# A change to a kernel

A Trainium2 kernel in raw Bass. Each change is traced through the code before it is run; then its result is given, and at the end why.

## The inputs

From the reference program:

~~~python
kernel_name = 'mk_adaln_d1_jaxref_r4_cf4cc1'
~~~

The reference program's inputs, by name, type and shape:

~~~text
L0_attn_x: float32 [4, 2048, 256]
L0_attn_Wq: float32 [256, 256]
L0_attn_Wk: float32 [256, 256]
L0_attn_Wv: float32 [256, 256]
L0_attn_Wo: float32 [256, 256]
L0_ffn_norm_gamma: float32 [256]
L0_ffn_slot_norm_gamma: float32 [256]
L0_ffn_slot_embeds: float32 [8, 128, 256]
L0_ffn_w1: float32 [8, 256, 1024]
L0_ffn_b1: float32 [8, 1024]
L0_ffn_w2: float32 [8, 1024, 256]
L0_ffn_b2: float32 [8, 256]
L0_c: float32 [4, 256]
L0_wmod: float32 [256, 1536]
~~~

## The kernel

This version passes the check below. Parts that the changes do not touch are left out, as marked.

~~~python
import concourse.bass as bass
from concourse import mybir
from contextlib import ExitStack
import numpy as np
B, T, D = 4, 2048, 256
H, HD = 16, 16
P = 128
NT = T // P
NC = 4
CH = T // NC
KD = D // P
E, S, HID = 8, 128, 1024
M = E * S
JH = HID // P
PARTS = 3
PROWS = PARTS * HD
SLOTS = 6
KROWS = SLOTS * HD
BROWS = KROWS + PARTS
NMX = 3
NST = 3
LN_EPS = 1e-5
NEG = -1e30
LOWEST = -3e38
SCALE = HD ** -0.5
HG = 4
NG = H // HG
NK = NG * NC
VC = HD + 1
def steps_of_chunk(k):
    return 4 * (k % NC) + 4
STEPS = [(k, j) for k in range(NK) for j in range(steps_of_chunk(k))]
NSTEP = len(STEPS)
FIRST_STEP = [STEPS.index((k, 0)) for k in range(NK)]
LAST_STEP = [FIRST_STEP[k] + steps_of_chunk(k) - 1 for k in range(NK)]
def diagonal(s):
    k, j = STEPS[s]
    return max(j - 4 * (k % NC), -1)
UNITS = []
for _s in range(NSTEP):
    _r = max(diagonal(_s), 0)
    _n = {0: 1, 1: 1, 2: 2, 3: 4}[_r]
    UNITS += [(_s, _h, _n, CH - _r * P) for _h in range(0, HG, _n)]
SU = len(UNITS)
FIRST_UNIT = [[u[0] for u in UNITS].index(s) for s in range(NSTEP)]
LAST_UNIT = [FIRST_UNIT[s + 1] - 1 if s + 1 < NSTEP else SU - 1 for s in range(NSTEP)]
def max_units_of_chunk(k):
    c = k % NC
    for h in range(HG):
        yield k, h, "diag", 0, 0
        yield k, h, "odd", 0, 0
        yield k, h, "even", 0, 0
        for kc in range(c):
            for r in range(4):
                yield k, h, "full", r, kc
ROWS_BEHIND = 4
MAXES = []
for _k in range(NK):
    _of = list(max_units_of_chunk(_k))
    if _k:
        _of.insert(ROWS_BEHIND, (_k - 1, 0, "rows", 0, 0))
    MAXES += _of
MAXES.append((NK - 1, 0, "rows", 0, 0))
MU = len(MAXES)
ROWS_AT = [next(m for m, x in enumerate(MAXES) if x[0] == k and x[2] == "rows") for k in range(NK)]
LAST_MAX = [max(m for m, x in enumerate(MAXES) if x[0] == k and x[2] != "rows") for k in range(NK)]
FIRST_MAX = [next(m for m, x in enumerate(MAXES) if x[0] == k) for k in range(NK)]
FIRST_WITH_MAXES = 7
EARLY = FIRST_MAX[2]
def early_by(n):
    return EARLY * (n + 1 - FIRST_WITH_MAXES) // (NT - FIRST_WITH_MAXES)
def values_by(i):
    return EARLY + 2 * (i + 1) + i // 2
def max_pace():
    behind = 8
    goals = [(0, values_by(7))] + [(FIRST_UNIT[FIRST_STEP[k]], min(MU, ROWS_AT[k] + behind)) for k in range(1, NK - 1)]
    goals.append((FIRST_UNIT[FIRST_STEP[NK - 1]] - behind, MU))
    corners = [goals[0]]
    while corners[-1] != goals[-1]:
        u0, m0 = corners[-1]
        corners.append(max((x for x in goals if x[0] > u0), key=lambda x: ((x[1] - m0) / (x[0] - u0), x[0])))
    out = []
    for (u0, m0), (u1, m1) in zip(corners, corners[1:]):
        out += [m0 + -((m0 - m1) * (u - u0) // (u1 - u0)) for u in range(u0, u1)]
    return out + [MU] * (SU - len(out))
MAXES_BY = max_pace()
WEIGH_BEHIND, EVAC_BEHIND, TURN_BEHIND, GATHER_BEHIND = 3, 5, 8, 9
def after_units(last, behind):
    out = {}
    for i, u in enumerate(last):
        out.setdefault(u + behind, []).append(i)
    return out
LAST_UNIT_OF_CHUNK = [LAST_UNIT[LAST_STEP[k]] for k in range(NK)]
WEIGH_AFTER = after_units([LAST_UNIT[s | 1] for s in range(NSTEP)], WEIGH_BEHIND)
EVAC_AFTER = after_units(LAST_UNIT_OF_CHUNK, EVAC_BEHIND)
TURN_AFTER = after_units(LAST_UNIT_OF_CHUNK, TURN_BEHIND)
GATHER_AFTER = after_units(LAST_UNIT_OF_CHUNK, GATHER_BEHIND)
ESLOTS = 4
QU = 2 * NC
HIDDEN_BANK = [6, 0]
BESIDE = [("turn", 0, 0), ("turn", 0, 1), ("turn", 1, 0), ("turn", 1, 1),
          ("project", 0, 0), ("project", 0, 1), ("project", 1, 0), ("project", 1, 1),
          ("turn", 2, 0), ("turn", 2, 1), ("project", 2, 0), ("project", 2, 1),
          ("norm", 0, 0), ("norm", 0, 1), ("norm", 1, 0), ("norm", 1, 1), ("norm", 2, 0), ("norm", 2, 1)]
BESIDE_AT = [FIRST_UNIT[FIRST_STEP[NK - 1]] + i for i in
             (-7, -6, -5, -4, -2, -1, 1, 2, 12, 13, 16, 17, 21, 22, 26, 32, 40, 45)]
def bank_beside(x):
    return NST + x % NMX
PROJ_BANK = [bank_beside(BESIDE.index(("project", i // 2, i % 2))) for i in range(6)] + [6, 7]
RSETS = 5
SETS_OF_BATCH = [5, 3, 3, 3]
def set_of(b, i):
    return i % SETS_OF_BATCH[b]
def set_parked(b, i):
    before = [(d, j) for d in range(b + 1) for j in range(QU) if d < b or j <= i]
    return 32 * sum(set_of(d, j) == set_of(b, i) for d, j in before)
def adaln_block(nc, x, Wq, Wk, Wv, Wo, norm_gamma, slot_gamma, slot_embeds, w1, b1, w2, b2, cond, wmod,
                rope_cos, rope_sin, ident_in, mask_in, maskT_in, out):
    f32, bf16 = mybir.dt.float32, mybir.dt.bfloat16
    ALU, ACT, AX = mybir.AluOpType, mybir.ActivationFunctionType, mybir.AxisListType
    x1_park = nc.dram_tensor("x1_park", (B, P, NT * D), f32, kind="Internal").ap()
    q_park = nc.dram_tensor("q_parts", (PROWS, H, T), bf16, kind="Internal").ap()
    k_park = nc.dram_tensor("k_parts", (PROWS + PARTS, H, T), bf16, kind="Internal").ap()
    mod_park = nc.dram_tensor("modulation", (B, 4 * D), f32, kind="Internal").ap()
    nc.disable_value_cache = True
    ctx = ExitStack()
    with ctx:
        def sb(name, shape, dt=f32):
            return ctx.enter_context(nc.sbuf_tensor(name, shape, dt))
        def sem(name):
            return ctx.enter_context(nc.semaphore(name))
        snT = sb("snT", [P, KD, M])
        wqkT = sb("wqkT", [P, KD, 4, P])
        wvT = sb("wvT", [P, KD, D])
        woT = sb("woT", [P, KD, D])
        wogT = sb("wogT", [P, KD, D])
        modb = sb("modb", [P, 4, D])
        modcol = sb("modcol", [P, 8, B])
        ident = sb("ident", [P, P])
        identb = sb("identb", [P, P], bf16)
        maskTb = sb("maskTb", [P, HG, P], bf16)
        maskb = sb("maskb", [P, 4, P], bf16)
        zerosb = sb("zerosb", [P, P], bf16)
        ones = sb("ones", [P, P])
        gamcol = sb("gamcol", [P, KD])
        b1T = sb("b1T", [P, E * JH + KD])
        siluT = sb("siluT", [P, KD, B])
# ... lines 148 to 172 left out
        def view(r, a, n, dt=f32):
            v = r[:, a:a + n]
            return v if dt == f32 else v.bitcast(dt)
        kst = [view(R1, 8192 * i, 4096, bf16).rearrange("p (h t) -> p h t", h=HG) for i in range(2)]
        qst = [view(R1, 8192 * i + 4096, 4096, bf16).rearrange("p (h t) -> p h t", h=HG) for i in range(2)]
# ... lines 178 to 190 left out
        OT = view(R3, 0, 4096).rearrange("p (k t) -> p k t", k=KD)
# ... lines 192 to 194 left out
        L = view(R1, 0, 16384).rearrange("p (n m) -> p n m", m=M)
# ... lines 196 to 201 left out
        NR = 3
# ... lines 203 to 221 left out
        ps = ctx.enter_context(nc.psum_tensor("ps", [P, 8, 512], f32))
# ... lines 223 to 267 left out
        s_mx = sem("max_block_in_psum")
        s_mxf = sem("max_block_reduced")
# ... lines 270 to 318 left out
        s_x1r = [sem(f"x1_reloaded{c}") for c in range(NC)]
        s_cm = sem("combined_in_psum")
        s_o = sem("out_tile_ready")
        s_out = sem("out_stored")
# ... lines 323 to 325 left out
        BIAS_USES = [6, 5, 5]
        LOAD_USES = [1, 2]
        def load_group(eng, g, tokens, loaded):
            heads = slice(HG * g, HG * g + HG)
            for a, n, at in ((0, 48, 0), (48, 16, 0), (64, 32, 0)):
                eng.dma_start(qst[g % 2][a:a + n, :, tokens], q_park[at:at + n, heads, tokens]).then_inc(loaded, 16)
            for a, n, at in ((0, 48, 0), (48, 32, 16), (80, 16, 32), (96, 3, 48)):
                eng.dma_start(kst[g % 2][a:a + n, :, tokens], k_park[at:at + n, heads, tokens]).then_inc(loaded, 16)
        block = ctx.enter_context(nc.Block())
        @block.sync
        def _(sp):
            sp.dma_start(ident[:, :], ident_in).then_inc(s_w, 16)
            sp.dma_start(pc[0:B, :], cond).then_inc(s_w, 16)
            def load_x(b):
                xi = x[b].rearrange("(t p) d -> p t d", p=P)
                for c in range(NC):
                    sp.dma_start(xh[:, 4 * c:4 * c + 4, :], xi[:, 4 * c:4 * c + 4, :]).then_inc(s_x[c], 16)
# ... lines 343 to 380 left out
            for b in range(B):
                def load_bias(k):
                    g, c = divmod(k, NC)
                    sp.wait_ge(s_mxf, b * MU + (ROWS_AT[k] + 1 + NMX))
                    for h in range(HG):
                        sp.dma_start(qst[g % 2][KROWS:BROWS, h, c * CH:(c + 1) * CH],
                                     nrow[4 * PARTS * h:4 * PARTS * (h + 1), k % 3, :]).then_inc(s_bias[k % 3], 16)
                for k in range(NK):
# ... lines 389 to 392 left out
                    if k == 0:
                        sp.wait_ge(s_o, b * NT) if b else None
                        sp.dma_start(modb[:, :, :].rearrange("p n d -> p (n d)"), mod_park[b:b + 1, :].to_broadcast([P, 4 * D])
                                     ).then_inc(s_modl, 16)
# ... lines 397 to 400 left out
                def load_first(e):
                    sp.dma_start(w1s[e % NR], w1[e].rearrange("(k p) h -> p k h", p=P)).then_inc(s_ew1[e % NR], 16)
                def load_second(e):
                    sp.dma_start(w2s[e % NR], w2[e].rearrange("(j p) d -> p j d", p=P)).then_inc(s_ew2[e % NR], 16)
# ... lines 405 to 428 left out
        def _(pe):
# ... lines 430 to 446 left out
                       start=f == 0, stop=f == 1)
            for n in range(2):
                for f in range(KD):
                    last = mm(ps[0:B, 2 + n, :], siluT[:, f, :], wmod_sb[:, f, (n + 1) * 512:(n + 2) * 512],
                              start=f == 0, stop=f == 1)
            last.then_inc(s_modp, 1)
            def turn_xhat(b, c):
                pe.wait_ge(s_xh, b * NC + c + 1)
                for k in range(KD):
                    if c:
                        pe.wait_ge(s_te, b * 8 + 2 * c + k - 1)
                    for r in range(4):
                        last = tr(ps[:, 6 + k, r * P:(r + 1) * P], xh[:, 4 * c + r, k * P:(k + 1) * P], ident[:, :])
                    last.then_inc(s_tp, 1)
            def project(b, i):
                c, qk = divmod(i, 2)
                if qk == 0:
                    pe.wait_ge(s_te, b * 8 + 2 * c + 2)
                if c:
                    pe.wait_ge(s_rab, b * QU + i - 1)
                elif b and qk:
                    pe.wait_ge(s_eo, b * E)
                elif b == 0 and qk == 0:
                    pe.wait_ge(s_mrow, 1)
                for f in range(2):
                    for k in range(KD):
                        last = mm(ps[:, 2 + 2 * qk + f, :], wqkT[:, k, 2 * qk + f, :],
                                  hT[:, k, c * CH:(c + 1) * CH], start=k == 0, stop=k == 1)
                last.then_inc(s_qk, 1)
            def max_unit(b, m):
                k, h, kind, r, kc = MAXES[m]
                g, c = divmod(k, NC)
                bank = NST + m % NMX
                if m == FIRST_MAX[k]:
                    if g == 0:
                        if c == 0:
                            pe.wait_ge(s_rab, (b + 1) * QU)
                            pe.wait_ge(s_id, 1)
                        pe.wait_ge(s_ldf[c], (b + 1) * 112)
                    elif c == 0:
                        pe.wait_ge(s_ld[g % 2], (b * LOAD_USES[g % 2] + (g + 1) // 2) * 112)
                pe.wait_ge(s_mxf, b * MU + (m + 1))
                def qt(i):
                    return qst[g % 2][0:KROWS, h, i * P:(i + 1) * P]
                def kt(i, n):
                    return kst[g % 2][0:KROWS, h, i * P:(i + n) * P]
                if kind == "rows":
                    pe.wait_ge(s_nm, b * NK + (k + 1))
                    last = tr(ps[0:PARTS * HG * 4, bank, 0:P // 2].bitcast(bf16),
                              negp[:, :, :, :].rearrange("p h s t -> p (h s t)"), identb[:, :])
                elif kind == "diag":
                    mm(ps[:, bank, :], identb[:, :], maskb[:, :, :].rearrange("p r t -> p (r t)"),
                       start=True, stop=True)
                    for i in range(4):
                        last = mm(ps[:, bank, i * P:(i + 1) * P], qt(4 * c + i), kt(4 * c + i, 1),
                                  start=False, stop=True, skip_group_check=True)
                elif kind == "odd":
                    mm(ps[:, bank, 0:P], qt(4 * c + 1), kt(4 * c, 1), start=True, stop=True)
                    last = mm(ps[:, bank, P:4 * P], qt(4 * c + 3), kt(4 * c, 3), start=True, stop=True)
                elif kind == "even":
                    last = mm(ps[:, bank, 0:2 * P], qt(4 * c + 2), kt(4 * c, 2), start=True, stop=True)
                else:
                    last = mm(ps[:, bank, :], qt(4 * c + r), kt(4 * kc, 4), start=True, stop=True)
                last.then_inc(s_mx, 1)
            def combine(b, n):
                if n == 0:
                    pe.wait_ge(s_eo, b * E + E)
                    pe.wait_ge(s_ec, b * E + E)
                    if b + 1 < B:
                        pe.wait_ge(s_te, (b + 1) * 8 + 8)
                else:
                    pe.wait_ge(s_o, b * NT + n - 1)
                for e in range(E):
                    last = mm(ps[:, 6 + n % 2, 0:D + 1], EcT[:, e, n * P:(n + 1) * P], eo[:, e, :],
                              start=e == 0, stop=e == E - 1)
                last.then_inc(s_cm, 1)
            for c in range(NC):
                turn_xhat(0, c)
            for i in range(QU):
                project(0, i)
            pe.wait_ge(s_w2, 96)
            for w in (2, 3):
                for k in range(KD):
                    for r in range(2):
                        tr(ps[:, w - 2, (2 * k + r) * P:(2 * k + r + 1) * P], pw[:, w, r, k * P:(k + 1) * P], ident[:, :])
            pe.wait_ge(s_te, 8)
            tr(ps[:, 7, 0:E * JH + KD], pb1[0:E * JH + KD, :], ident[0:E * JH + KD, 0:E * JH + KD]).then_inc(s_pt, 1)
            for m in range(EARLY):
                max_unit(0, m)
            for b in range(B):
                def values(i):
                    if i >= 2:
                        pe.wait_ge(s_vf, b * 8 + i - 1)
                    elif i == 0:
                        if b:
                            pe.wait_ge(s_o, b * NT)
                        else:
                            pe.wait_ge(s_pe_, 3)
                    for r in range(2):
                        t = 2 * i + r
                        for k in range(KD):
                            last = mm(ps[:, 6 + i % 2, r * D:(r + 1) * D], hT[:, k, t * P:(t + 1) * P], wvT[:, k, :],
                                      start=k == 0, stop=k == 1)
                    last.then_inc(s_v, 1)
                def score_unit(u):
                    s, h0, n, w = UNITS[u]
                    k, j = STEPS[s]
                    g, c = divmod(k, NC)
                    if s == FIRST_STEP[k] and u == FIRST_UNIT[s]:
                        pe.wait_ge(s_bias[k % 3], (b * BIAS_USES[k % 3] + k // 3 + 1) * 64)
                    if u >= NST:
                        pe.wait_ge(s_ex, b * SU + (u + 1 - NST))
                    bank = ps[:, u % NST, :]
                    for i in range(n):
                        last = mm(bank[:, i * w:(i + 1) * w], kst[g % 2][0:BROWS, h0 + i, j * P:(j + 1) * P],
                                  qst[g % 2][0:BROWS, h0 + i, (c + 1) * CH - w:(c + 1) * CH],
                                  start=i == 0, stop=True, skip_group_check=True)
                    if diagonal(s) >= 0:
                        last = mm(bank[:, 0:n * w].rearrange("p (n w) -> p n w", n=n)[:, :, 0:P], identb[:, :],
                                  maskTb[:, 0:n, :], start=False, stop=True, skip_group_check=True)
                    last.then_inc(s_st, 1)
                def weigh(s):
                    k, j = STEPS[s]
                    g, c = divmod(k, NC)
                    w = CH - max(diagonal(s), 0) * P
                    if j == 0:
                        if k:
                            pe.wait_ge(s_ev, b * NK + k)
                        else:
                            pe.wait_ge(s_vone, b + 1)
                    pe.wait_ge(s_ex, b * SU + (LAST_UNIT[s] + 1))
                    for h in range(HG):
                        last = mm(ps[32 * h:32 * h + VC, 6, CH - w:CH], vall[:, j, HG * g + h, :], Eb[s % ESLOTS][:, h, 0:w],
                                  start=j == 0, stop=True, skip_group_check=True)
                    last.then_inc(s_pvq, 1)
                def output_transposes(k):
                    pe.wait_ge(s_ev, b * NK + (k + 1))
                    if k:
                        pe.wait_ge(s_on, b * NK + k)
                    for r in range(4):
                        last = tr(ps[:, 7, r * P:(r + 1) * P], outT[k % 2][:, r * P:(r + 1) * P], ident[:, :])
                    last.then_inc(s_ot, 1)
                m = EARLY
                for i in range(8):
                    values(i)
                    while m < values_by(i):
                        max_unit(b, m)
                        m += 1
                pe.wait_ge(s_vf, b * 8 + 8)
                if b == 0:
                    pe.wait_ge(s_sn, 1)
                    for k in range(KD):
                        for e in range(E):
                            if k and e % 4 == 0:
                                pe.wait_ge(s_pe_, 4 + e // 4)
                            last = tr(ps[:, 6 + e // 4, (e % 4) * P:(e % 4 + 1) * P], pse[:, e, k * P:(k + 1) * P], ident[:, :])
# ... lines 603 to 607 left out
                def turn_output(c, k, bank):
                    pe.wait_ge(s_on, b * NK + 3 * NC + 1 + c)
                    for r in range(4):
                        last = tr(ps[:, bank, r * P:(r + 1) * P], otok[:, 4 * c + r, k * P:(k + 1) * P], ident[:, :])
                    last.then_inc(s_otp, 1)
                def output_projection(i):
                    pe.wait_ge(s_ote, b * 8 + 2 * (i // 2) + 2)
                    for r in range(2):
                        t = 2 * i + r
                        for k in range(KD):
                            last = mm(ps[:, PROJ_BANK[i], r * D:(r + 1) * D], OT[:, k, t * P:(t + 1) * P], wogT[:, k, :],
                                      start=k == 0, stop=k == 1)
                    last.then_inc(s_pj, 1)
                def turn_norm(c, k, bank):
                    pe.wait_ge(s_nx, b * 4 + c + 1)
                    for r in range(4):
                        last = tr(ps[:, bank, r * P:(r + 1) * P], xres[:, 4 * c + r, k * P:(k + 1) * P], ident[:, :])
                    last.then_inc(s_xtp, 1)
                def beside(x):
                    if x == 0:
                        pe.wait_ge(s_mxf, (b + 1) * MU + NMX)
                        pe.wait_ge(s_wog, b + 1)
                    elif x >= NMX:
                        kind, c, i = BESIDE[x - NMX]
                        if kind == "turn":
                            pe.wait_ge(s_ote, b * 8 + 2 * c + i + 1)
                        elif kind == "project":
                            pe.wait_ge(s_x1, b * 8 + 2 * c + i + 1)
                        else:
                            pe.wait_ge(s_xte, b * 8 + 2 * c + i + 1)
                    kind, c, i = BESIDE[x]
                    if kind == "turn":
                        turn_output(c, i, bank_beside(x))
                    elif kind == "project":
                        output_projection(2 * c + i)
                    else:
                        turn_norm(c, i, bank_beside(x))
                for u in range(SU):
                    while m < MAXES_BY[u]:
                        max_unit(b, m)
                        m += 1
                    score_unit(u)
# ... lines 650 to 658 left out
                def logits(n):
                    if n % 4 == 0:
                        pe.wait_ge(s_xte, b * 8 + n // 2 + 2)
                    if n >= 2:
                        pe.wait_ge(s_Lc, b * 16 + n - 1)
                    elif n == 0:
                        pe.wait_ge(s_xte, b * 8 + 6)
                    else:
                        pe.wait_ge(s_ex, (b + 1) * SU)
                    for mh in range(2):
# ... lines 669 to 672 left out
                def turn_logits(v):
                    c, e = divmod(v, E)
                    pe.wait_ge(s_Lc, b * 16 + 4 * c + 4)
                    if v >= 2:
                        pe.wait_ge(s_ltc, b * 32 + v - 1)
                    elif v == 0:
                        pe.wait_ge(s_x1, b * 8 + 8)
                    for r in range(4):
                        last = tr(ps[:, 6 + v % 2, r * P:(r + 1) * P], L[:, 4 * c + r, e * P:(e + 1) * P], ident[:, :])
                    last.then_inc(s_lt, 1)
# ... lines 683 to 692 left out
                    logits(n)
                    if n == 6:
                        for k in range(KD):
                            turn_norm(NC - 1, k, k)
                    if n >= 4:
                        turn_logits(2 * (n - 4))
                        turn_logits(2 * (n - 4) + 1)
                for v in range(24, 32):
                    turn_logits(v)
                def broadcast(i):
                    pe.wait_ge(s_dg, b * 8 + i + 1)
                    if i >= 2:
                        pe.wait_ge(s_be, b * 8 + i - 1)
                    mm(ps[:, 4 + i % 2, :], ones[:, :], diag[:, :, :].rearrange("p r t -> p (r t)"),
                       start=True, stop=True).then_inc(s_bc, 1)
                pe.wait_ge(s_ltc, b * 32 + 32)
                broadcast(0)
                broadcast(1)
                for n in range(NT):
                    if n % 4 == 0:
                        pe.wait_ge(s_xn, b * 4 + n // 4 + 1)
                    pe.wait_ge(s_ed, b * 16 + n + 1)
                    for i in range(4):
                        k, mh = (i % 2, i // 2) if n == NT - 1 else (i // 2, i % 2)
                        last = mm(ps[:, 2 * k + mh, :], xn[:, n, k * P:(k + 1) * P], L[:, n, mh * 512:(mh + 1) * 512],
                                  start=n == 0, stop=n == NT - 1)
                        if n == NT - 1 and i == 1:
                            last.then_inc(s_slh, 1)
                    last.then_inc(s_sl, 1)
                    if 1 <= n <= 4:
                        broadcast(n + 1)
                broadcast(6)
                broadcast(7)
                pe.wait_ge(s_sT, b * 4 + 2)
                def hidden(e):
                    pe.wait_ge(s_ew1[e % NR], b * 16 * len(range(e % NR, E, NR)) + 16 * (e // NR + 1))
                    if e == 1:
                        pe.wait_ge(s_sT, b * 4 + 4)
                    if e >= 2:
                        pe.wait_ge(s_g, b * 8 + e - 1)
                    for j in range(JH):
                        for k in range(KD):
                            last = mm(ps[:, HIDDEN_BANK[e % 2] + j // 4, (j % 4) * P:(j % 4 + 1) * P],
                                      w1s[e % NR][:, k, j * P:(j + 1) * P], slotsT[:, k, e * P:(e + 1) * P],
                                      start=k == 0, stop=k == 1)
                    last.then_inc(s_h, 1)
                def expert_out(e):
                    pe.wait_ge(s_ew2[e % NR], b * 16 * len(range(e % NR, E, NR)) + 16 * (e // NR + 1))
                    pe.wait_ge(s_g, b * 8 + e + 1)
                    if e >= 2:
                        pe.wait_ge(s_eo, b * 8 + e - 1)
                    for j in range(JH):
                        last = mm(ps[:, 4 + e % 2, 0:D], hTe[e % 2][:, j, :], w2s[e % NR][:, j, :],
                                  start=j == 0, stop=j == JH - 1)
                    last.then_inc(s_y, 1)
                pe.wait_ge(s_be, b * 8 + 8)
                hidden(0)
                for e in range(E):
                    if e + 1 < E:
                        hidden(e + 1)
                    elif b + 1 < B:
                        turn_xhat(b + 1, 0)
                    expert_out(e)
                if b + 1 < B:
                    turn_xhat(b + 1, 1)
                    project(b + 1, 0)
                    turn_xhat(b + 1, 2)
                    project(b + 1, 1)
                    turn_xhat(b + 1, 3)
                    for i in range(2, QU):
                        combine(b, i - 2)
                        project(b + 1, i)
                    m = 0
                    for n in range(QU - 2, NT):
                        combine(b, n)
                        while m < early_by(n):
                            max_unit(b + 1, m)
                            m += 1
                else:
                    for n in range(NT):
                        combine(b, n)
        @block.scalar
        def _(act):
            A = nc.scalar.activation
            act.dma_start(wmod_sb, wmod.rearrange("(k p) n -> p k n", p=P)).then_inc(s_wm, 16)
            for j, src in enumerate((rope_cos, rope_sin)):
                act.dma_start(table[:, j, :], src.rearrange("(h i) t -> i h t", i=HD // 2)).then_inc(s_tab, 16)
            act.wait_ge(s_w, 32)
            A(psq[0:B, :], pc[0:B, :], ACT.Exp, scale=-1.0).then_inc(s_silu_e, 1)
            act.wait_ge(s_pt, 1)
            for w in range(2):
                for k in range(KD):
                    last = nc.scalar.copy(wqkT[:, k, 2 * w:2 * w + 2, :].rearrange("p r t -> p (r t)"),
                                          ps[:, w, k * 256:(k + 1) * 256])
            last.then_inc(s_pe_, 1)
            act.wait_ge(s_pt, 2)
            nc.scalar.copy(siluT[:, :, :].rearrange("p k b -> p (k b)"), ps[:, 4, 0:KD * B]).then_inc(s_pe_, 1)
            def modulated(b, c):
                for k in range(KD):
                    act.wait_ge(s_tp, b * 8 + 2 * c + k + 1)
                    A(hT[:, k, c * CH:(c + 1) * CH], ps[:, 6 + k, :], ACT.Identity, bias=modcol[:, k, b:b + 1],
                      scale=modcol[:, 4 + k, b:b + 1]).then_inc(s_te, 1)
            def parts(b, i):
                qk = i % 2
                act.wait_ge(s_rr, b * QU + i + 1)
                nc.scalar.copy(rope_part[set_of(b, i)][qk], rope_out[set_of(b, i)]).then_inc(s_p0, 1)
                act.wait_ge(s_r2, b * QU + i + 1)
                nc.scalar.copy(rope_part[set_of(b, i)][1 - qk], rope_out[set_of(b, i)]).then_inc(s_p1, 1)
            act.wait_ge(s_mod, 1)
            for c in range(NC):
                modulated(0, c)
            for i in range(QU):
                parts(0, i)
            act.wait_ge(s_pt, 3)
            for w, dst in ((0, wvT), (1, woT)):
                for k in range(KD):
                    nc.scalar.copy(dst[:, k, :], ps[:, w, k * 256:(k + 1) * 256])
            nc.scalar.copy(b1T[:, :], ps[:, 7, 0:E * JH + KD]).then_inc(s_pe_, 1)
            act.wait_ge(s_w3, 32)
            for e in range(E):
                last = A(psquares[:, e, :], pse[:, e, :], ACT.Square, accum_out=ssq[:, e:e + 1])
            last.then_inc(s_pss, 1)
            for b in range(B):
                for i in range(8):
                    act.wait_ge(s_v, b * 8 + i + 1)
                    nc.scalar.copy(vall[:, 2 * i:2 * i + 2, :, 0:HD],
                                   ps[:, 6 + i % 2, :].rearrange("p (t h d) -> p t h d", t=2, h=H)).then_inc(s_vf, 1)
                def evacuate(k):
                    act.wait_ge(s_pvq, b * NSTEP + (LAST_STEP[k] + 1))
                    if k >= 2:
                        act.wait_ge(s_ot, b * NK + (k - 1))
                    nc.scalar.copy(outT[k % 2], ps[:, 6, :]).then_inc(s_ev, 1)
                if b == 0:
                    for k in range(KD):
                        for n in range(2):
                            act.wait_ge(s_pt, 4 + 2 * k + n)
                            A(snT[:, k, n * 512:(n + 1) * 512], ps[:, 6 + n, :], ACT.Identity, scale=gamcol[:, k:k + 1]).then_inc(s_pe_, 1)
                for u, (s, h0, n, w) in enumerate(UNITS):
                    if u == FIRST_UNIT[s] and s >= ESLOTS:
                        act.wait_ge(s_pvq, b * NSTEP + (s + 1 - ESLOTS))
                    act.wait_ge(s_st, b * SU + (u + 1))
                    A(Eb[s % ESLOTS][:, h0:h0 + n, 0:w], ps[:, u % NST, 0:n * w].rearrange("p (n w) -> p n w", n=n),
                      ACT.Exp, scale=SCALE).then_inc(s_ex, 1)
                    if u == LAST_UNIT_OF_CHUNK[1]:
                        act.wait_ge(s_out, b * 16 * NC) if b else None
                        for i in range(QU - SETS_OF_BATCH[b], QU):
                            act.wait_ge(s_pk[set_of(b, i)], set_parked(b, i))
                        load_group(act, 1, slice(0, T), s_ld[1])
                    for g in range(2, NG):
                        if u == LAST_UNIT_OF_CHUNK[NC * (g - 1) - 1]:
                            load_group(act, g, slice(0, T), s_ld[g % 2])
# ... lines 844 to 846 left out
                def logits_tile(n):
                    act.wait_ge(s_L, b * 16 + n + 1)
                    if n % 4 == 0:
                        act.wait_ge(s_rn, b * 4 + n // 4 + 1)
                    buf = 4 - 2 * (n % 2)
                    A(L[:, n, :], ps[:, buf:buf + 2, :].rearrange("p n t -> p (n t)"), ACT.Identity, scale=rnorm[:, n:n + 1]
                      ).then_inc(s_Lc, 1)
# ... lines 854 to 859 left out
                def turned_logits(v):
                    act.wait_ge(s_lt, b * 32 + v + 1)
                    c, e = divmod(v, E)
                    nc.scalar.copy(EcT[:, e, c * CH:(c + 1) * CH], ps[:, 6 + v % 2, :]).then_inc(s_ltc, 1)
# ... lines 864 to 878 left out
                def broadcast(i):
                    act.wait_ge(s_bc, b * 8 + i + 1)
                    if i < 2:
                        dst = negMb[:, i * 512:(i + 1) * 512]
                    elif i < 6:
                        dst = negcb[:, (i - 2) * 512:(i - 1) * 512]
                    else:
                        dst = rdb[:, (i - 6) * 512:(i - 5) * 512]
                    nc.scalar.copy(dst, ps[:, 4 + i % 2, :]).then_inc(s_be, 1)
# ... lines 888 to 890 left out
                for n in range(NT):
                    if n % 3 == 2:
                        act.wait_ge(s_edg, b * 5 + n // 3 + 1)
                    else:
                        act.wait_ge(s_eds, b * 11 + n - n // 3 + 1)
                    A(L[:, n, :], L[:, n, :], ACT.Exp).then_inc(s_ed, 1)
# ... lines 897 to 909 left out
                def combine_exponential(e):
                    act.wait_ge(s_lsub, b * 8 + e + 1)
                    A(EcT[:, e, :], EcT[:, e, :], ACT.Exp).then_inc(s_ec, 1)
# ... lines 913 to 927 left out
                def store(c):
                    act.wait_ge(s_o, b * 16 + 4 * c + 4)
                    act.dma_start(ob[:, 4 * c:4 * c + 4, :], x1[:, 4 * c:4 * c + 4, :]).then_inc(s_out, 16)
                if b + 1 < B:
# ... lines 932 to 938 left out
                    for c in range(1, NC):
                        store(c)
                else:
                    for c in range(NC):
                        store(c)
        @block.gpsimd
        def _(pool):
            G = nc.gpsimd
# ... lines 947 to 950 left out
            def third_part(b, i):
                pool.wait_ge(s_p1, b * QU + i + 1)
                G.tensor_tensor(out=rope_rest[set_of(b, i)], in0=rope_out[set_of(b, i)], in1=rope_part[set_of(b, i)][1 - i % 2],
                                op=ALU.subtract).then_inc(s_p2[i % 2], 1)
            def rotate(b, i):
                pool.wait_ge(s_rab, b * QU + i + 1)
                v = rope_prod[set_of(b, i)]
                G.tensor_tensor(out=v[:, 0, :], in0=v[:, 0, :], in1=v[:, 3, :], op=ALU.subtract)
                G.tensor_tensor(out=v[:, 1, :], in0=v[:, 1, :], in1=v[:, 2, :], op=ALU.add).then_inc(s_rr, 1)
            def rope_units(b):
                for i in range(QU):
                    rotate(b, i)
                    if i and (b or i % 2):
                        third_part(b, i - 1)
                if b:
                    third_part(b, QU - 1)
            def ln1_deviation(b):
                pool.wait_ge(s_var1, b + 1)
                G.tensor_tensor(out=rstd[:, :], in0=veps[:, :], in1=neghalf[:, :], op=ALU.pow).then_inc(s_sd1, 1)
# ... lines 970 to 974 left out
            for b in range(B):
                if b:
                    pool.wait_ge(s_cm, b * NT)
                G.memset(vall[:, :, :, HD:VC], 1.0).then_inc(s_vone, 1)
                def ln2_deviation(c):
                    pool.wait_ge(s_var, b * 4 + c + 1)
                    at = slice(4 * c, 4 * c + 4)
                    G.tensor_tensor(out=rstd[:, at], in0=veps[:, at], in1=neghalf[:, at], op=ALU.pow).then_inc(s_sd, 1)
                def shifted(c):
                    pool.wait_ge(s_h0, b * 4 + c + 1)
                    v = xn[:, 4 * c:4 * c + 4, :]
                    G.tensor_tensor(out=v, in0=v, in1=modb[:, 1:2, :].to_broadcast([P, 4, D]),
                                    op=ALU.add).then_inc(s_h1, 1)
                def inverse_norm(c):
                    pool.wait_ge(s_sq, b * 4 + c + 1)
                    at = slice(4 * c, 4 * c + 4)
                    G.tensor_tensor(out=rnorm[:, at], in0=ssq[:, at], in1=neghalf[:, at], op=ALU.pow).then_inc(s_rn, 1)
# ... lines 992 to 1015 left out
        def _(dve):
            V = nc.vector
            n_own = [0]
            def link(ins):
                n_own[0] += 1
                ins.then_inc(s_dvb, 1)
                dve.wait_ge(s_dvb, n_own[0])
# ... lines 1023 to 1029 left out
            def statistics(src, c):
                for r in range(4):
                    t = 4 * c + r
                    last = V.bn_stats(stats[:, t, :], src[:, t, :])
                link(last)
                for r in range(4):
                    t = 4 * c + r
                    last = V.bn_aggr(mv[:, t, :], stats[:, t, :])
                link(last)
            def normalised(dst, src, t):
                return V.tensor_scalar(dst[:, t, :], src[:, t, :], mv[:, t, 0:1], rstd[:, t:t + 1], ALU.subtract, ALU.mult)
            def ln1_statistics(b, c):
                dve.wait_ge(s_x[c], (b + 1) * 16)
                statistics(xh, c)
                if c == NC - 1:
                    V.tensor_scalar(veps[:, :], mv[:, :, 1], LN_EPS, None, ALU.add).then_inc(s_var1, 1)
            def ln1_norm(b):
                dve.wait_ge(s_sd1, b + 1)
                for c in range(NC):
                    for r in range(4):
                        last = normalised(xh, xh, 4 * c + r)
                    last.then_inc(s_xh, 1)
            def products(b, i):
                c, qk = divmod(i, 2)
                dve.wait_ge(s_qk, b * QU + i + 1)
                if i == 1:
                    dve.wait_ge(s_tp, b * 8 + 8)
                elif i >= SETS_OF_BATCH[b]:
                    dve.wait_ge(s_pk[set_of(b, i)], set_parked(b, i - SETS_OF_BATCH[b]))
                cs = table[:, :, c * CH:(c + 1) * CH]
                v = rope_prod[set_of(b, i)]
                for f in range(2):
                    last = V.tensor_tensor(out=v[:, 2 * f:2 * f + 2, :],
                                           in0=ps[:, 2 + 2 * qk + f, :].unsqueeze(1).to_broadcast([P, 2, CH]), in1=cs, op=ALU.mult)
                last.then_inc(s_rab, 1)
            def remainder(b, i):
                dve.wait_ge(s_p0, b * QU + i + 1)
                V.tensor_tensor(out=rope_out[set_of(b, i)], in0=rope_out[set_of(b, i)], in1=rope_part[set_of(b, i)][i % 2],
                                op=ALU.subtract).then_inc(s_r2, 1)
            def third_of_k(c):
                i = 2 * c + 1
                dve.wait_ge(s_p1, i + 1)
                V.tensor_tensor(out=rope_rest[set_of(0, i)], in0=rope_out[set_of(0, i)], in1=rope_part[set_of(0, i)][0],
                                op=ALU.subtract).then_inc(s_p2[1], 1)
            def reduce_unit(b, m):
                k, h, kind, r, kc = MAXES[m]
                bank = NST + m % NMX
                if kind == "rows":
                    if k >= 3:
                        dve.wait_ge(s_bias[k % 3], (b * BIAS_USES[k % 3] + k // 3) * 64)
                    dve.wait_ge(s_mx, b * MU + (m + 1))
                    V.tensor_copy(nrow[:, k % 3, :], ps[0:PARTS * HG * 4, bank, 0:P // 2].bitcast(bf16)).then_inc(s_mxf, 1)
                    return
                of = pm[:, k % 2, h]
                dve.wait_ge(s_mx, b * MU + (m + 1))
                mx = lambda o, i: V.tensor_reduce(o, i, AX.X, ALU.max)
                if kind == "diag":
                    last = mx(of[:, :, 0], ps[:, bank, :].rearrange("p (r t) -> p r t", t=P))
                elif kind == "odd":
                    mx(of[:, 1, 1:2], ps[:, bank, 0:P])
                    last = mx(of[:, 3, 1:2], ps[:, bank, P:4 * P])
                elif kind == "even":
                    last = mx(of[:, 2, 1:2], ps[:, bank, 0:2 * P])
                else:
                    last = mx(of[:, r, 2 + kc:3 + kc], ps[:, bank, :])
                last.then_inc(s_mxf, 1)
                if m in LAST_MAX:
                    negmax(b, k)
            def negmax(b, k):
                dve.wait_ge(s_mxf, b * MU + (LAST_MAX[k] + 1 + NMX))
                V.tensor_reduce(negm[:, :, :], pm[:, k % 2, :, :, 0:2 + k % NC], AX.X, ALU.max, negate=True).then_inc(s_own_nm, 1)
                at = 4 * (b * NK + k)
                dve.wait_ge(s_own_nm, at + 1)
                V.tensor_copy(negp[:, :, 0, :], negm[:, :, :]).then_inc(s_own_nm, 1)
                dve.wait_ge(s_own_nm, at + 2)
                V.tensor_tensor(out=negr[:, :, :], in0=negm[:, :, :], in1=negp[:, :, 0, :], op=ALU.subtract).then_inc(s_own_nm, 1)
                dve.wait_ge(s_own_nm, at + 3)
                V.tensor_copy(negp[:, :, 1, :], negr[:, :, :]).then_inc(s_own_nm, 1)
                dve.wait_ge(s_own_nm, at + 4)
                V.tensor_tensor(out=negp[:, :, 2, :], in0=negr[:, :, :], in1=negp[:, :, 1, :], op=ALU.subtract).then_inc(s_nm, 1)
# ... lines 1110 to 1120 left out
            link(V.tensor_scalar(sign, gates, 0.0, 2.0, ALU.is_ge, ALU.mult))
            link(V.scalar_tensor_tensor(out=mag, in0=gates, scalar=-1.0, in1=gates, op0=ALU.mult, op1=ALU.max))
            link(V.tensor_scalar(mag, mag, 0.25, None, ALU.max))
            V.scalar_tensor_tensor(out=gates, in0=sign, scalar=-1.0, in1=mag, op0=ALU.add, op1=ALU.mult).then_inc(s_mrow, 1)
            dve.wait_ge(s_tab, 32)
            products(0, 0)
            products(0, 1)
            remainder(0, 0)
            for i in range(2, QU):
                products(0, i)
                remainder(0, i - 1)
                if i % 2:
# ... lines 1133 to 1139 left out
            for m in range(EARLY):
                reduce_unit(0, m)
            dve.wait_ge(s_w3, 32)
            dve.wait_ge(s_pe_, 3)
            V.tensor_scalar(gamcol[:, :], b1T[:, E * JH:E * JH + KD], float(D) ** 0.5, None, ALU.mult)
            dve.wait_ge(s_pss, 1)
            V.tensor_scalar(ssq[:, 0:E], ssq[:, 0:E], 1e-24, None, ALU.max).then_inc(s_psm, 1)
            dve.wait_ge(s_psd, 1)
            link(V.tensor_scalar(rnorm[:, 0:E], rnorm[:, 0:E], float(D) ** 0.5, None, ALU.mult))
# ... lines 1149 to 1152 left out
            for b in range(B):
                def gather(k):
                    g, c = divmod(k, NC)
                    if k == 0:
                        for i in range(QU - SETS_OF_BATCH[b], QU):
                            dve.wait_ge(s_pk[set_of(b, i)], set_parked(b, i))
                    dve.wait_ge(s_ot, b * NK + (k + 1))
                    src = ps[:, 7, :].rearrange("p (t h i) -> p t h i", t=4, h=HG)
                    V.reciprocal(rden[:, :, :], src[:, :, :, HD]).then_inc(s_own_rd, 1)
                    dve.wait_ge(s_own_rd, b * NK + (k + 1))
                    V.tensor_tensor(out=otok[:, 4 * c:4 * c + 4, HG * HD * g:HG * HD * (g + 1)].rearrange("p t (h d) -> p t h d", h=HG),
                                    in0=src[:, :, :, 0:HD], in1=rden[:, :, :].unsqueeze(3).to_broadcast([P, 4, HG, HD]),
                                    op=ALU.mult).then_inc(s_on, 1)
                def turned(c, k):
                    dve.wait_ge(s_otp, b * 8 + 2 * c + k + 1)
                    V.tensor_copy(OT[:, k, c * CH:(c + 1) * CH], ps[:, bank_beside(BESIDE.index(("turn", c, k))), :]
                                  ).then_inc(s_ote, 1)
                def residual(c):
                    if c == 0:
                        dve.wait_ge(s_xr, b * 16 + 16)
                    for i in (2 * c, 2 * c + 1):
                        dve.wait_ge(s_pj, b * 8 + i + 1)
                        v = xres[:, 2 * i:2 * i + 2, :].rearrange("p t d -> p (t d)")
                        V.tensor_tensor(out=v, in0=ps[:, PROJ_BANK[i], :], in1=v, op=ALU.add).then_inc(s_x1, 1)
                def ln2_statistics(c):
                    dve.wait_ge(s_x1, b * 8 + 2 * c + 2)
                    statistics(xres, c)
                    V.tensor_scalar(veps[:, 4 * c:4 * c + 4], mv[:, 4 * c:4 * c + 4, 1], LN_EPS, None, ALU.add).then_inc(s_var, 1)
                def ln2_norm(c):
                    dve.wait_ge(s_sd, b * 4 + c + 1)
                    dve.wait_ge(s_park[c], (b + 1) * 16)
                    for r in range(4):
                        last = normalised(xres, xres, 4 * c + r)
                    last.then_inc(s_nx, 1)
                    dve.wait_ge(s_ote, b * 8 + 2 * c + 2)
                    dve.wait_ge(s_nx, b * 4 + c + 1)
                    V.tensor_tensor(out=xn[:, 4 * c:4 * c + 4, :], in0=xres[:, 4 * c:4 * c + 4, :],
                                    in1=modb[:, 2:3, :].to_broadcast([P, 4, D]), op=ALU.mult).then_inc(s_h0, 1)
                def modulated(c):
                    for k in range(KD):
                        dve.wait_ge(s_xtp, b * 8 + 2 * c + k + 1)
                        V.tensor_scalar(xnT[:, k, c * CH:(c + 1) * CH], ps[:, bank_beside(BESIDE.index(("norm", c, k))), :],
                                        modcol[:, 6 + k, b:b + 1], modcol[:, 2 + k, b:b + 1], ALU.mult, ALU.add).then_inc(s_xte, 1)
                def sum_squares(c):
                    dve.wait_ge(s_h1, b * 4 + c + 1)
                    for r in range(4):
                        t = 4 * c + r
                        last = V.scalar_tensor_tensor(out=squares[c % 2][:, r, :], in0=xn[:, t, :], scalar=1.0, in1=xn[:, t, :],
                                                      op0=ALU.mult, op1=ALU.mult, accum_out=ssq[:, t:t + 1])
                    link(last)
                    V.tensor_scalar(ssq[:, 4 * c:4 * c + 4], ssq[:, 4 * c:4 * c + 4], 1e-24, None, ALU.max).then_inc(s_sq, 1)
                m = EARLY
                while m < values_by(7):
                    reduce_unit(b, m)
                    m += 1
                for u in range(SU):
                    while m < MAXES_BY[u]:
                        reduce_unit(b, m)
                        m += 1
                    for k in GATHER_AFTER.get(u, ()):
# ... lines 1213 to 1243 left out
                def slot_max(v):
                    c, e = divmod(v, E)
                    dve.wait_ge(s_ltc, b * 32 + v + 1)
                    V.tensor_reduce(maxM[:, e, c:c + 1], EcT[:, e, c * CH:(c + 1) * CH], AX.X, ALU.max).then_inc(s_lmx, 1)
                for n in range(NT):
                    dve.wait_ge(s_Lc, b * 16 + n + 1)
                    V.tensor_reduce(negc[:, n:n + 1], L[:, n, :], AX.X, ALU.max, negate=True).then_inc(s_Lm, 1)
                    if n >= 4:
                        slot_max(2 * (n - 4))
                        slot_max(2 * (n - 4) + 1)
                for v in range(24, 32):
                    slot_max(v)
                def build_diag(col, i):
                    if i:
                        dve.wait_ge(s_bc, b * 8 + i)
                    V.tensor_tensor(out=diag[:, :, :], in0=ident[:, :].unsqueeze(1).to_broadcast([P, 4, P]),
                                    in1=col.unsqueeze(2).to_broadcast([P, 4, P]), op=ALU.mult).then_inc(s_dg, 1)
                dve.wait_ge(s_lmx, b * 33 + 32)
                V.tensor_reduce(negM[:, :], maxM[:, :, :], AX.X, ALU.max, negate=True).then_inc(s_lmx, 1)
                dve.wait_ge(s_lmx, b * 33 + 33)
                build_diag(negM[:, 0:4], 0)
                build_diag(negM[:, 4:8], 1)
                dve.wait_ge(s_be, b * 8 + 2)
                for n in range(NT):
                    if n % 3 != 2:
                        V.tensor_tensor(out=L[:, n, :], in0=L[:, n, :], in1=negMb, op=ALU.add).then_inc(s_eds, 1)
                    if 1 <= n <= 4:
                        build_diag(negc[:, 4 * n - 4:4 * n], n + 1)
                    if n >= 8:
                        e = n - 8
                        if e == 0:
                            dve.wait_ge(s_be, b * 8 + 6)
                        dve.wait_ge(s_ld1, b * 16 + 2 * e + 2)
                        V.tensor_tensor(out=EcT[:, e, :], in0=EcT[:, e, :], in1=negcb, op=ALU.add).then_inc(s_lsub, 1)
                link(V.tensor_tensor(out=dsum[:, :], in0=dsum2[:, :, 0], in1=dsum2[:, :, 1], op=ALU.add))
                link(V.reciprocal(dsum[:, :], dsum[:, :]))
                build_diag(dsum[:, 0:4], 6)
                build_diag(dsum[:, 4:8], 7)
                dve.wait_ge(s_be, b * 8 + 8)
                dve.wait_ge(s_slh, b + 1)
                for mh in range(2):
                    if mh:
                        dve.wait_ge(s_sl, b * 16 + 16)
                    for k in range(KD):
                        V.scalar_tensor_tensor(out=slotsT[:, k, mh * 512:(mh + 1) * 512], in0=ps[:, 2 * k + mh, :],
                                               scalar=gamcol[:, k:k + 1], in1=rdb[:, mh * 512:(mh + 1) * 512],
                                               op0=ALU.mult, op1=ALU.mult).then_inc(s_sT, 1)
                dve.wait_ge(s_sT, b * 4 + 4)
                link(V.memset(eo[:, :, D:D + 1], 1.0))
                def expert_bias(e):
                    dve.wait_ge(s_y, b * 8 + e + 1)
                    V.tensor_tensor(out=eo[:, e, 0:D], in0=ps[:, 4 + e % 2, 0:D], in1=b2b[:, e, :], op=ALU.add).then_inc(s_eo, 1)
                dve.wait_ge(s_b2, b * 16 + 16)
                for e in range(E):
                    if b + 1 < B:
                        if e < 2:
                            ln1_statistics(b + 1, 2 * e)
                            ln1_statistics(b + 1, 2 * e + 1)
                        elif e == 4:
                            ln1_norm(b + 1)
                    expert_bias(e)
                tmp = [diag[:, 0:2, :].rearrange("p r t -> p (r t)"), diag[:, 2:4, :].rearrange("p r t -> p (r t)")]
                def out_tile(n):
                    if n % 4 == 0:
                        dve.wait_ge(s_x1r[n // 4], (b + 1) * 16)
                    dve.wait_ge(s_cm, b * 16 + n + 1)
                    bank = 6 + n % 2
                    link(V.reciprocal(rcd[:, n % 2:n % 2 + 1], ps[:, bank, D:D + 1]))
                    link(V.scalar_tensor_tensor(out=tmp[n % 2], in0=ps[:, bank, 0:D], scalar=rcd[:, n % 2:n % 2 + 1],
                                                in1=modb[:, 3, :], op0=ALU.mult, op1=ALU.mult))
                    V.tensor_tensor(out=x1[:, n, :], in0=x1[:, n, :], in1=tmp[n % 2], op=ALU.add).then_inc(s_o, 1)
                if b + 1 < B:
                    products(b + 1, 0)
                    products(b + 1, 1)
                    remainder(b + 1, 0)
                    for i in range(2, QU):
                        out_tile(i - 2)
                        remainder(b + 1, i - 1)
                        products(b + 1, i)
                    m = 0
                    for n in range(QU - 2, NT):
                        out_tile(n)
                        if n == QU - 1:
                            remainder(b + 1, QU - 1)
                        while m < early_by(n):
                            reduce_unit(b + 1, m)
                            m += 1
                else:
                    for n in range(NT):
                        out_tile(n)
_INS = ["L0_attn_x", "L0_attn_Wq", "L0_attn_Wk", "L0_attn_Wv", "L0_attn_Wo", "L0_ffn_norm_gamma",
        "L0_ffn_slot_norm_gamma", "L0_ffn_slot_embeds", "L0_ffn_w1", "L0_ffn_b1", "L0_ffn_w2", "L0_ffn_b2",
        "L0_c", "L0_wmod"]
def _constants():
    half = HD // 2
    inv_freq = (np.float32(1.0) / np.float32(10000.0) ** (np.arange(half, dtype=np.float32) / np.float32(half))).astype(np.float32)
    ang = (np.arange(T, dtype=np.float32)[None, :] * inv_freq[:, None]).astype(np.float32)
    tri = np.where(np.arange(P)[None, :] <= np.arange(P)[:, None], 0.0, NEG).astype(np.float32)
    ang = np.tile(ang, (H, 1))
    return {"rope_cos": np.cos(ang).astype(np.float32), "rope_sin": np.sin(ang).astype(np.float32),
            "ident": np.eye(P, dtype=np.float32), "mask": np.tile(tri, (1, 4)), "maskT": np.ascontiguousarray(tri.T)}
def kernel(**inputs):
    import numpy as _np
    import concourse.bacc as _bacc
    from concourse import mybir as _mybir
    from concourse.bass_utils import run_bass_kernel_spmd as _run
    nc = _bacc.Bacc("TRN2", target_bir_lowering=False, num_devices=1)
    arrays, args = {}, []
    given = {name: _np.ascontiguousarray(inputs[name]) for name in _INS}
    given.update(_constants())
    for name, a in given.items():
        arrays[f"in_{name}_dram"] = a
        args.append(nc.dram_tensor(f"in_{name}_dram", a.shape, _mybir.dt.from_np(a.dtype), kind="ExternalInput").ap())
    args.append(nc.dram_tensor("out_0_dram", (B, T, D), _mybir.dt.float32, kind="ExternalOutput").ap())
    adaln_block(nc, *args)
    r = _run(nc, [arrays], core_ids=[0])
    return r.results[0]["out_0_dram"]
~~~

## The check

Each version is built for the chip and then run in the instruction-level simulator with its race detector on. The run must end, and the outputs must be finite and agree with the reference within bounds. A version can fail by a data race, a semaphore race, a deadlock, NaN or inf, wrong values, a read of memory that it has not written, or a refusal by the build. The simulator fills memory that was never written with NaN and refuses most reads of bytes that still belong to an earlier tile.

## Change 1, to the kernel above

~~~diff
--- before.py
+++ after.py
@@ -69,6 +69,8 @@
 EARLY = FIRST_MAX[2]
 def early_by(n):
     return EARLY * (n + 1 - FIRST_WITH_MAXES) // (NT - FIRST_WITH_MAXES)
+def blocks_in_tile(n):
+    return range(early_by(n - 1), min(early_by(n), early_by(n - 1) + E // 2)) if n >= FIRST_WITH_MAXES else range(0)
 def values_by(i):
     return EARLY + 2 * (i + 1) + i // 2
 def max_pace():
@@ -519,7 +521,10 @@
                 for e in range(E):
                     last = mm(ps[:, 6 + n % 2, 0:D + 1], EcT[:, e, n * P:(n + 1) * P], eo[:, e, :],
                               start=e == 0, stop=e == E - 1)
-                last.then_inc(s_cm, 1)
+                    if e == E - 1:
+                        last.then_inc(s_cm, 1)
+                    elif b + 1 < B and e % 2 == 0 and e // 2 < len(blocks_in_tile(n)):
+                        max_unit(b + 1, blocks_in_tile(n)[e // 2])
             for c in range(NC):
                 turn_xhat(0, c)
             for i in range(QU):
@@ -765,6 +770,7 @@
                     m = 0
                     for n in range(QU - 2, NT):
                         combine(b, n)
+                        m += len(blocks_in_tile(n))
                         while m < early_by(n):
                             max_unit(b + 1, m)
                             m += 1
@@ -1317,14 +1323,17 @@
                     products(b + 1, 1)
                     remainder(b + 1, 0)
                     for i in range(2, QU):
+                        products(b + 1, i)
                         out_tile(i - 2)
                         remainder(b + 1, i - 1)
-                        products(b + 1, i)
                     m = 0
                     for n in range(QU - 2, NT):
+                        for m in blocks_in_tile(n):
+                            reduce_unit(b + 1, m)
                         out_tile(n)
                         if n == QU - 1:
                             remainder(b + 1, QU - 1)
+                        m = max(early_by(n - 1), 0) + len(blocks_in_tile(n))
                         while m < early_by(n):
                             reduce_unit(b + 1, m)
                             m += 1
~~~

### Trace

1. Hunks in order.
 - `blocks_in_tile(n)`: a host-side index range.
 - PE `combine`: max units placed between its accumulating matmuls (banks 6/7 against 3 to 5; `s_cm`, `s_mx`, `s_mxf`).
 - PE tail: `m` advances by the units already issued.
 - DVE: `products(b+1,i)` moves ahead of `out_tile(i-2)` and `remainder(b+1,i-1)`; up to four `reduce_unit` calls move ahead of `out_tile(n)`; `m` is recomputed.

2. Counts. Chunk 0 has 4*3=12 units. Chunk 1 has 4*7+1=29, so EARLY=41. `early_by` for n=6..15 gives 0,4,9,13,18,22,27,31,36,41. The ranges are n=7: 0..3; n=8: 4..7, leaving 8; n=9: 9..12; n=15: 36..39, leaving 40. In `combine`, e=0,2,4,6 issue indices 0..3, so every range member is issued. PE `m` runs 4, 8→9, 13. DVE sets `m` to 4+4=8 and reduces 8, then 9+4=13. At n=6, `max(early_by(5),0)` is 0. Both engines visit 0..40 once, in one order.

3. Do the inserted matmuls break the combine accumulation? `combine` writes `ps[:, 6 + n % 2, ...]`; units write `NST + m % NMX`, banks 3, 4, 5. The Trainium skill's PSUM page says a first matmul clears written-bits only in its own 2 KiB bank and the quadrants written. The rows transpose, m=16, uses bank 4. The open group keeps its bits. `s_cm` is incremented only at e=7, and that page has matmuls completing in program order, so it covers all eight.

4. Can PE and DVE lock at n=7? PE passes `s_o >= b*NT+6` (tiles 0..5), issues e=0, then unit 0. Its `s_rab` wait needs all eight products; `products(b+1,7)` now runs in the i=7 trip, before `out_tile(5)`. Unit 3 waits for base+4 on `s_mxf`: the three initial counts plus the reduction of unit 0. DVE reduces 0..3 before `out_tile(7)`, so that count arrives before DVE waits for `s_cm`. With the old DVE order this would stall; here both sides moved.

5. Middle and last trips. At n=8, `combine` needs tiles 0..6, complete. Units 4..7 alternate with their reductions, then e=7, `out_tile(8)`, unit 8. `negmax` for chunk 0 follows unit 11 in n=9; the rows unit 16 is in n=10 and waits for `s_nm`, already produced. At n=15, 36..39 precede tile 15 and unit 40 follows, on both engines.

6. Does moving `products` close a cycle? `products(i)` needs `project(i)`, queued behind `combine(i-2)`, whose `s_o` wait covers tiles through i-4. DVE has finished `out_tile(i-3)`. For i=3, `combine(1)` needs zero new tiles. `project(i)` needs only `products(i-2)`. No cycle appears.

7. Rope sets: batches 1..3 have three sets. `products(3)` waits until part 0 is parked, which needs `remainder(0)`; before `products(i)`, remainders through i-2 are issued, while i-3 is needed. `third_part(i-3)` on Pool follows `rotate(i-2)`, fed by `products(i-2)`. At i=7 the need is remainder 4, and remainder 5 is issued. `remainder(i-1)` uses another set, and set reuse remains behind `s_pk`.

8. Does `products(2)` overwrite something tile 0 needs? All three sets are live from here on, while `x1`, `modb` and `diag` serve later tiles or stores. An overlap would already damage those. `products` reads banks 2 to 5 and `out_tile` reads 6/7. Unit 0 in bank 3 waits for all `s_rab` counts, so it cannot meet the last product reads.

9. Could `s_ldf[0]` depend on `remainder(b+1,7)`, now behind reductions 0..3? If the transfer queue parked i=7 before loading chunk 0, PE and DVE would deadlock. The data of chunk 0 comes from i=0,1, and the waits are per chunk. The issuing lines of qkv_transfers are left out; nothing printed makes chunk 0 wait for i=7. Chunk 1 is first needed at unit 12, in n=9, after remainder 7.

10. DVE statistics buffers: `link` numbers follow emission order, so their waits stay matched. `pm`, `nrow` and `negp` keep their reduction order. `tmp[n%2]` and `rcd` are touched only by `out_tile`, whose order is unchanged.

11. The riskiest access is unit 0 inside `combine(7)`; early reductions and the `s_rab`/`s_mxf` waits close it on the printed lines. The remaining exposure is a hang through the unseen load order. The forecast is a pass.

Verdict before the run: it passes the check (chance of passing: 73 in 100).

### Result

The version passed the check. It also gave the right result on a Trainium2 chip.

## Why change 1 passed

A near version failed with a data race:

~~~text
PsumBankConflict: PSUM bank conflict (core 0): DVE READ(ps) and the earlier PE WRITE(ps) both use PSUM bank 4, partitions 0-31, and nothing orders them: the earlier instruction is PE instruction #3266 and engine DVE is only synchronized with PE instructions through #3256.
Prior Instruction I-5838 :  PE Matmult out=[dt.float32@ps_set+2176:[[4096, 128], [1, 384]]] in=[dt.bfloat16@R1_set:[[32768, 96], [1, 384]], dt.bfloat16@R1_set+8576:[[32768, 96], [1, 128]]] start_tensor_calc=True stop_tensor_calc=True tile_size=(128, 128) tile_position=(0, 0)  update:S[max_block_in_psum]++1
[cut]
~~~

From that version to this one:

~~~diff
--- before.py
+++ after.py
@@ -1334,5 +1334,5 @@
                         if n == QU - 1:
                             remainder(b + 1, QU - 1)
-                        m = early_by(n - 1) + len(blocks_in_tile(n))
+                        m = max(early_by(n - 1), 0) + len(blocks_in_tile(n))
                         while m < early_by(n):
                             reduce_unit(b + 1, m)
~~~

The version holds because max units that PE now issues inside `combine` have matching reductions ahead of `out_tile(n)` on DVE, and both engines walk units 0 to 40 once. The easy place to break this is the DVE index at n=6. There `early_by(5)` is 41 * (-1) // 9 = -5 and `early_by(6)` is 0. `max(early_by(n - 1), 0)` starts `m` at 0, so nothing is reduced.

The near version had `m = early_by(n - 1) + len(blocks_in_tile(n))`, so `m` started at -5. Python accepts `MAXES[-5]`. The wait on `s_mx` then asked for `(b + 1) * MU - 4`, which the previous batch had already met, and -5 % 3 = 1 selects bank 4.

PE enters `combine(7)` after tiles 0 to 5. It can issue units 0 and 1 while DVE is still at n=6. The message's PE write to bank 4, columns 128 to 511, with operands at R1 and R1+8576, is the second matmul of unit 1 ("odd", head 0). The DVE instruction is not identified; it is likely `reduce_unit(b + 1, -5)`, though -2 also maps to bank 4.

The deciding rule, in the code, is that the wait threshold must count the unit whose bank is read. The PSUM page of the Trainium skill independently makes two engines in one bank and quadrant at the same time a collision.

The trace in hindsight. The forecast was right. Step 2 decided it: it recounted the ranges and evaluated `max(early_by(5),0)` as 0, but it did not say that `early_by(5)` is -5 or what the clamp prevents. Step 4 supplied the other half, the reductions placed before `out_tile(7)`.

Step 6 is false in "`project(i)` needs only `products(i-2)`": for even i it also waits for `s_te` at `b * 8 + 2 * c + 2`.

Step 10 is false in "`tmp[n%2]` and `rcd` are touched only by `out_tile`": `tmp` is two views of `diag`, which `build_diag` writes. Those writes, and the PE broadcasts that read them, come before the first `out_tile`, so the change does not disturb them.

Step 8's "All three sets are live from here on" and step 9's load order rested on left-out lines. The pass settles the feared hang for the build that was run, and the chip result agrees.

To carry over. When a loop's start index is replaced by a formula on the previous trip, evaluate it for the first trip: a negative index is legal in Python and turns semaphore thresholds into ones already met.
